# A change to a kernel

A Trainium2 kernel in raw Bass. Each change is traced through the code before it is run; then its result is given, and at the end why.

## The inputs

The reference program's inputs, by name, type and shape:

~~~text
L0_attn_a_hidden_states: float32 [4, 256, 512]
L0_attn_a_w_attn: float32 [512, 1536]
L0_attn_a_b_attn: float32 [1536]
L0_attn_a_w_proj: float32 [512, 512]
L0_attn_a_b_proj: float32 [512]
L0_attn_b_w_gate: float32 [1376, 512]
L0_attn_b_w_up: float32 [1376, 512]
L0_attn_b_w_down: float32 [512, 1376]
L0_ffn_gate_w: float32 [513, 3]
L0_ffn_gate_b: float32 [3]
L0_ffn_w1: float32 [3, 512, 512]
L0_ffn_b1: float32 [3, 512]
L0_ffn_w2: float32 [3, 512, 512]
L0_ffn_b2: float32 [3, 512]
~~~

## The kernel

This version passes the check below. Parts that the changes do not touch are left out, as marked.

~~~python
from contextlib import ExitStack
from typing import NamedTuple
import numpy as np
import concourse.bass as bass
from concourse import mybir
F32 = mybir.dt.float32
F32R = mybir.dt.float32r
BF16 = mybir.dt.bfloat16
U16 = mybir.dt.uint16
I32 = mybir.dt.int32
ALU = mybir.AluOpType
ACT = mybir.ActivationFunctionType
AX = mybir.AxisListType
P = 128
# ... lines 15 to 23 left out
    def __init__(self, sem, per, base=0):
        self.sem, self.per, self.base = sem, per, base
# ... lines 26 to 29 left out
def need(eng, signal, step, k):
    if signal.count(step, k) > 0:
        eng.wait_ge(signal.sem, signal.count(step, k))
# ... lines 33 to 111 left out
    HD = D // H
    turned = np.arange(D).reshape(2, H // 2, HD).transpose(0, 2, 1).reshape(D)
    return np.concatenate([turned, D + turned, 2 * D + np.arange(D)])
def build(nc, x_in, w_attn, b_attn, w_proj, b_proj, w_gate, w_up, w_down,
          gate_w, gate_b, w1_in, b1_in, w2_in, b2_in, k_alibi, q_alibi, out):
    B, S, D = x_in.shape
    H = k_alibi.shape[1]
    HD = D // H
    KC = D // P
    T = B * S // P
    TB = S // P
    E = w1_in.shape[0]
    I = w_gate.shape[1]
    IC = (I + P - 1) // P
    IM = I // D * D
    IT = I - IM
    G = 4
    NG = H // G
    HT = D // P
# ... lines 131 to 133 left out
    SCALE = 1.0 / HD
    KEEP = I - I // 2
    BITS = 31
    AIM = KEEP - LADDER // 2
    VISION = int(S * 0.3)
    GROUPS = ((0, B - 2), (B - 2, B))
    assert TB == 2 and D == 512 and B >= 4
    with ExitStack() as ctx:
        def sem(name):
            return ctx.enter_context(nc.semaphore(name))
        def sig(name, per):
            return Signal(sem(name), per)
        SIZE = {F32: 4, F32R: 4, I32: 4, BF16: 2, U16: 2}
        at = [32 * ((nc.sbuf_base + 31) // 32)]
        def sb(name, shape, dt, offset=None):
            n = SIZE[dt]
            for s in shape[1:]:
                n *= s
            if offset is None:
                offset = at[0]
                at[0] += 32 * ((n + 31) // 32)
                assert at[0] <= nc.sbuf_usable_end, (name, at[0])
            assert offset + n <= nc.sbuf_usable_end, (name, offset + n)
            return nc.alloc_sbuf_tensor_at(name, shape, dt, offset=offset)
        x_sb = sb("x_sb", [P, T, D], F32)
        ident = sb("ident", [P, P], F32)
# ... lines 160 to 182 left out
        b2_at = at[0]
# ... lines 184 to 190 left out
        coef = sb("coef", [P, T, E], F32)
# ... lines 192 to 218 left out
        H_AT = G_AT + W
        assert arena + H_AT + W <= nc.sbuf_usable_end, arena + H_AT + W - nc.sbuf_usable_end
# ... lines 221 to 227 stand in the diff
        wproj_at = at[0]
# ... lines 229 to 231 left out
        rowsT_hi = sb("rowsT_hi", [P, KC, S], F32R)
        rowsT_lo = sb("rowsT_lo", [P, KC, S], F32R)
# ... lines 234 to 252 left out
        rstd = sb("rstd", [P, TB], F32)
# ... lines 254 to 260 stand in the diff
                    sb(name + "_hi", shape, F32R, arena + high_at))
# ... lines 262 to 265 left out
        at[0] = arena + FFN_AT
# ... lines 267 to 275 left out
        at[0] = past_hT
# ... lines 277 to 295 left out
        at[0] = arena + H_AT + MAIN
# ... lines 297 to 299 left out
        at[0] = arena + W + MAIN
# ... lines 301 to 310 left out
        ps = ctx.enter_context(nc.psum_tensor("ps", [P, 8, 512], F32))
        x_first, x_next, x_rest = sem("x_first"), sem("x_next"), sem("x_rest")
        wqkv_in = [sem(f"wqkv_in{n}") for n in range(3)]
# ... lines 314 to 322 stand in the diff
        hT_ps = sig("hT_ps", TB)
        hT_ok = sig("hT_ok", TB)
# ... lines 325 to 332 stand in the diff
        part2 = sig("part2", 4)
        part3 = sig("part3", 4)
        cuts_out = [sig(f"cuts_out{half}", 16 * 2) for half in range(2)]
        SCATTERS = 2 * len(TERMS)
        scat = [sig(f"scat{half}", 16 * SCATTERS) for half in range(2)]
        GHALF = NG // 2
        s_ps = sig("s_ps", NG)
        max_ok = sig("max_ok", 2 * NG)
# ... lines 341 to 354 left out
        y_ps = sig("y_ps", TB)
# ... lines 356 to 359 left out
        group = GroupSignals(scaled=sig("route_scaled", 2), sums=sig("route_sums", 1), taken=sig("route_taken", 1),
                             shifted=sig("route_shifted", 1), exp=sig("route_exp", 1), rank=sig("route_rank", 1),
                             coef=sig("route_coef", 1))
# ... lines 363 to 365 left out
        ffn1 = FFNSignals(row=sig("ffn_row", 1), hT_ps=sig("ffn_hT_ps", 1), hT=sig("ffn_hT", 1),
                          hT_low=sig("ffn_hT_low", 1), pre=sig("ffn_pre", 2), fun=sig("ffn_fun", 4),
                          mix=sig("ffn_mix", 5), aT_ps=sig("ffn_aT_ps", 2), aT=sig("ffn_aT", 2),
                          aT_low=sig("ffn_aT_low", 2), y_ps=sig("ffn_y_ps", 1), y_add=sig("ffn_y_add", 1),
                          b2_add=sig("ffn_b2_add", E))
        ffn2 = ffn1.later(T)
        SLOW = 1 + 4 * BITS + 6
        mlp = MLPSignals(row=sig("mlp_row", 1), hT_ps=sig("mlp_hT_ps", 1), hT=sig("mlp_hT", 2),
                         hT_low=sig("mlp_hT_low", 1), gate=sig("mlp_gate", 1), up=sig("mlp_up", 1),
# ... lines 375 to 377 left out
                         y_ps=sig("mlp_y_ps", 1), y_add=sig("mlp_y_add", 1))
# ... lines 379 to 390 left out
        work = [ps[:, 6, :], ps[:, 7, :]]
        first_rows = [ps[:, 0, :], ps[:, 1, :]]
        maxima_bank = ps[:, 2, :].bitcast(BF16)
        HT_BANK, Y_BANK, AT_BANK = 6, 7, (4, 5)
        FIRST_HT_BANK = 5
        PROD_BANK = (6, 7, 6)
        CHECK_BANK = 7
# ... lines 398 to 405 stand in the diff
            for t, term in enumerate(TERMS):
                eng.dma_start(stack[t:TROWS:len(TERMS), hs, :],
                              cuts[side, half, term[side]].rearrange("(d h) t -> d h t", d=HD)
                              ).then_inc(scat[half].sem, 16)
# ... lines 410 to 415 left out
        def _(sp):
            sp.dma_start(x_sb[:, 0:TB, :], x_v[:, 0:TB, :]).then_inc(x_first, 16)
            def load_part(n):
# ... lines 419 to 432 stand in the diff
            sp.dma_start(bias_cuts.rearrange("i (p n) -> p i n", p=P), bias_parts[:, :, :]).then_inc(bias_out, 16)
            sp.wait_ge(bias_out, 16)
            sp.wait_ge(bias_zero, 2)
# ... lines 436 to 438 left out
                             bias_cuts[i:i + 1, D:]).then_inc(bias_rows, 16)
# ... lines 440 to 446 stand in the diff
            def gather(b, half, sides=range(2)):
                need(sp, sT_ps, b - 1, (half + 1) * GHALF)
                need(sp, cuts_out[half], b, 16 * 2)
                for side in sides:
                    send_rows(sp, b, half, side)
# ... lines 452 to 464 left out
            write_cuts(0, 1)
            gather(0, 0, (0,))
            gather(0, 1, (0,))
            sp.dma_start(x_sb[:, 2 * TB:T, :], x_v[:, 2 * TB:T, :]).then_inc(x_rest, 16)
            sp.dma_start(gate_row[:, :], gate_w.rearrange("d e -> (d e)").partition_broadcast(P)).then_inc(gate_in, 16)
# ... lines 470 to 480 stand in the diff
            need(sp, v_ps, B - 1, TB)
            load_experts(w1_in, w1_first[0], w1_here, (2,))
            send_maxima(B - 1)
            need(sp, v_out, B - 1, TB)
            sp.dma_start(b2_row[:, :, :].rearrange("p e n -> p (e n)"),
                         b2_in.rearrange("e n -> (e n)").partition_broadcast(P)).then_inc(b2_here, 16)
# ... lines 487 to 495 left out
            need(sp, mlp.gate, T - 1, 1)
            load_experts(w1_in, w1_second[0], w1_here, range(E))
            need(sp, mlp.up, T - 1, 1)
# ... lines 499 to 504 stand in the diff
        def _(pool):
            nc.gpsimd.memset(ident[:, :], 0.0).then_inc(ident_ok, 1)
            nc.gpsimd.memset(neg_half[:, :], -0.5).then_inc(ident_ok, 1)
            pool.wait_ge(ident_ok, 2)
            nc.gpsimd.affine_select(out=ident[:, :], in_=ident[:, :], compare_op=ALU.not_equal, fill=1.0,
                                    base=0, pattern=[[-1, P]], channel_multiplier=1).then_inc(ident_ok, 1)
            nc.gpsimd.memset(ones16[:, :], 1.0).then_inc(ident_ok, 1)
            def constants():
# ... lines 513 to 533 left out
                nc.gpsimd.tensor_tensor(text[:, :], ones32[:, :], vision[:, :], ALU.subtract).then_inc(consts, 1)
# ... lines 535 to 538 left out
            def ln(b):
                need(pool, stat, b, 2 * TB)
                nc.gpsimd.tensor_scalar(spread[:, :], moments[:, :, 1], EPS, None, ALU.add).then_inc(rstd_ok.sem, 1)
# ... lines 542 to 551 stand in the diff
            def norm_rstd(norm, t):
                need(pool, norm.stat, t, 2)
                need(pool, norm.rstd, t - 1, 3)
                nc.gpsimd.tensor_scalar(ln_spread[:, :], ln_moments[:, t, 1:2], EPS, None,
                                        ALU.add).then_inc(norm.rstd.sem, 1)
# ... lines 557 to 562 left out
            def scale_route(norm, route, k):
                first, last = GROUPS[k]
# ... lines 565 to 573 left out
            def weight_low(weight, w_high, w_low, use, e):
                need(pool, w_high, use, e + 1)
                raw, low, high = weight
                for c in range(KC):
                    last = nc.gpsimd.tensor_tensor(low[:, e, c], raw[:, e, c], high[:, e, c].bitcast(F32),
# ... lines 579 to 619 left out
        def _(act):
            def turned_rows(b):
                for j in range(TB):
                    need(act, hT_ps, b, j + 1)
                    nc.scalar.copy(rowsT_hi[:, :, j * P:(j + 1) * P],
                                   row_banks(b)[j].rearrange("p (c t) -> p c t", c=KC)).then_inc(hT_ok.sem, 1)
            def turned_heads(b):
                for j in range(TB):
                    bank = work[1 - j] if b < B - 1 else work[j]
                    need(act, oT_ps, b, j + 1)
# ... lines 630 to 636 stand in the diff
                               maxima_bank[0:MAX_PARTS * H, 0:S]).then_inc(nmT_ok.sem, 1)
# ... lines 638 to 651 stand in the diff
                    nc.scalar.activation(abs_junk[:, :], gate_v[:, 0:D, e], ACT.Copy,
                                         accum_out=gate_sum[:, e:e + 1]).then_inc(gate_ok, 1)
                    act.wait_ge(gate_ok, e + 1)
                nc.scalar.mul(gate_mean[:, :], gate_sum[:, :], -1.0 / D).then_inc(gate_ok, 1)
                act.wait_ge(gate_ok, E + 1)
                for e in range(E):
                    nc.scalar.activation(gate_v[:, 0:D, e], gate_v[:, 0:D, e], ACT.Identity,
                                         bias=gate_mean[:, e:e + 1]).then_inc(gate_ok, 1)
# ... lines 660 to 681 left out
            def normal_row(norm, n, done):
                need(act, norm.rstd, n, 3)
                nc.scalar.activation(h_cur[:, n % 2, :], x_sb[:, n, :], ACT.Identity, scale=ln_rstd[:, n:n + 1],
                                     bias=ln_shift[:, n:n + 1]).then_inc(done.sem, 1)
# ... lines 686 to 706 left out
                nc.scalar.activation(tiny[:, 10, 0:n], tiny[:, 0, 0:n], ACT.Exp).then_inc(group.exp.sem, 1)
# ... lines 708 to 723 stand in the diff
            turned_rows(1)
            need(act, cuts_out[1], 0, 16 * 2)
            send_rows(act, 0, 1, 1)
            for b in range(B - 1):
                if b == 1:
                    act.wait_ge(wproj_in, 16)
                    nc.scalar.copy(wproj_hi[:, :, :], wproj_raw[:, :, :]).then_inc(wproj_high, 1)
                if b >= 1:
                    turned_heads(b - 1)
                    turned_rows(b + 1)
# ... lines 734 to 747 stand in the diff
            for e in range(E):
# ... lines 749 to 855 left out
        def _(dve):
            def ln_moments_of(b):
                for j in range(TB):
                    nc.vector.bn_stats(stats[:, j, :], x_sb[:, b * TB + j, :]).then_inc(stat.sem, 1)
# ... lines 860 to 862 left out
            def ln_rows(b):
                need(dve, rstd_ok, b, 2)
                need(dve, hT_ps, b - 1, TB)
# ... lines 866 to 879 stand in the diff
                nc.vector.tensor_tensor(rowsT_lo[:, :, at_j], row_banks(b)[j].rearrange("p (c t) -> p c t", c=KC),
                                        rowsT_hi[:, :, at_j].bitcast(F32), ALU.subtract).then_inc(hT_low.sem, 1)
            def turned_heads_low(b, j):
                bank = work[1 - j] if b < B - 1 else work[j]
                need(dve, oT_ok, b, j + 1)
                nc.vector.tensor_tensor(oT_lo[:, j], bank.rearrange("p (c t) -> p c t", c=KC),
# ... lines 886 to 893 stand in the diff
                                        ALU.subtract).then_inc(wproj_low, 1)
# ... lines 895 to 910 stand in the diff
                    sl = slot[g % 2]
                    nc.vector.tensor_reduce(nmax[:, 0, g * G:(g + 1) * G],
                                            sl[:, 0, :].rearrange("p (h k) -> p h k", h=G),
                                            AX.X, ALU.max, negate=True).then_inc(max_ok.sem, 1)
                    nc.vector.tensor_reduce(nmax[:, 1, g * G:(g + 1) * G],
                                            sl[:, 1:3, :].rearrange("p s (h k) -> p (s h) k", h=2),
                                            AX.X, ALU.max, negate=True).then_inc(max_ok.sem, 1)
# ... lines 918 to 973 left out
            def x_plus(b, j):
                need(dve, y_ps, b, j + 1)
                x = x_sb[:, b * TB + j, :]
                nc.vector.tensor_tensor(x, work[j], x, ALU.add).then_inc(x_add.sem, 1)
# ... lines 978 to 992 left out
            def cut_biases():
# ... lines 994 to 1001 left out
                nc.vector.tensor_tensor(bias_parts[:, 2, :], bias_rest[:, :], bias_parts[:, 1, :],
                                        ALU.subtract).then_inc(bias_cut, 1)
            nc.vector.memset(bias1[0:65, :, :], 0.0).then_inc(bias_zero, 1)
            nc.vector.memset(bias_proj[0:65, :], 0.0).then_inc(bias_zero, 1)
# ... lines 1006 to 1008 left out
            attention_low(0)
            for j in range(TB):
# ... lines 1011 to 1039 stand in the diff
                elif g == 1:
                    turned_heads_low(b - 1, 0)
                    if b == 1:
                        projection_low()
                elif g == 2:
                    turned_heads_low(b - 1, 1)
                    value(b, 1)
                elif g == 3:
# ... lines 1048 to 1068 stand in the diff
                def __init__(self, route, k, bank, column):
                    self.route, self.group = route, route.groups[k]
                    self.first, self.last = GROUPS[k]
                    self.nb = self.last - self.first
                    self.t0, self.t1 = self.first * TB, self.last * TB
# ... lines 1074 to 1176 left out
            def last(g):
# ... lines 1178 to 1197 left out
            def mix(ffn, route, n, s):
# ... lines 1199 to 1202 left out
                if s == 0:
# ... lines 1204 to 1206 left out
                    nc.vector.scalar_tensor_tensor(out=act_tok[:, i, 0, :], in0=first, scalar=coef[:, n, 0:1],
                                                   in1=second, op0=ALU.mult, op1=ALU.add).then_inc(ffn.mix.sem, 1)
                else:
                    nc.vector.scalar_tensor_tensor(out=second, in0=second, scalar=1.0, in1=ps[:, 2 * i + 1, :],
                                                   op0=ALU.add, op1=ALU.mult).then_inc(ffn.mix.sem, 1)
                    nc.vector.tensor_scalar(first, first, coef_mid[:, 1, n:n + 1], None, ALU.mult
                                            ).then_inc(ffn.mix.sem, 1)
# ... lines 1214 to 1230 stand in the diff
                router = Router(route, 1, HT_BANK, 0)
                for n in range(1, T + 2):
# ... lines 1233 to 1240 left out
                    if n <= T:
                        mix(ffn, route, n - 1, 1)
                    if n == 1:
                        weights()
                    if n <= 2:
                        logit_rows(route, T - 3 + n)
# ... lines 1247 to 1253 stand in the diff
                    elif n == 4:
                        router.weights()
                        router.middle_weights()
                    if n < T:
                        mix(ffn, route, n, 0)
# ... lines 1259 to 1273 left out
            def search(n):
# ... lines 1275 to 1279 left out
                rows, size = size_rows(n)
# ... lines 1281 to 1353 left out
            def mlp_add(n):
                need(dve, mlp.y_ps, n, 1)
                x = x_sb[:, n, :]
                nc.vector.tensor_tensor(x, ps[:, Y_BANK, :], x, ALU.add).then_inc(mlp.y_add.sem, 1)
                need(dve, mlp.y_add, n, 1)
                norm_stats(norm4, n)
# ... lines 1360 to 1374 left out
            for c in range(KC):
                nc.vector.tensor_copy(wu_hi[:, c], wu_raw[:, c]).then_inc(wu_high, 1)
                dve.wait_ge(wu_high, c + 1)
                nc.vector.tensor_tensor(wu_lo[:, c], wu_raw[:, c], wu_hi[:, c].bitcast(F32),
                                        ALU.subtract).then_inc(wu_low, 1)
# ... lines 1380 to 1386 stand in the diff
                keep_mask(n, router.take_sums if n == T - 3 else None)
                product(n)
                keep_product(n)
                if n == T - 2:
                    for e in range(1, E):
# ... lines 1392 to 1397 stand in the diff
                    router.scores()
                    router.ranks()
                elif n == T - 2:
# ... lines 1401 to 1407 left out
        def _(pe):
            def turn_rows(b):
                need(pe, h_ok, b, TB)
                for j in range(TB):
                    if b >= 1:
                        need(pe, v_out, b - 1, j + 1)
                    if b >= 2 and j == 0:
                        need(pe, oT_low, b - 2, TB)
                    for c in range(KC):
# ... lines 1417 to 1472 stand in the diff
                        nc.tensor.matmul(work[j], heads[:, j, c, :], weight[:, c, :],
                                         start=(i == 0 and c == 0), stop=False)
                nc.tensor.matmul(work[j], ones16[0:65, :], bias_proj[0:65, :],
                                 start=False, stop=True).then_inc(y_ps.sem, 1)
# ... lines 1477 to 1503 left out
            def scores_t(b, g):
# ... lines 1505 to 1516 stand in the diff
                                 start=True, stop=False, skip_group_check=True)
# ... lines 1518 to 1598 left out
            def ffn_back(ffn, w2, use, m):
# ... lines 1600 to 1613 left out
                for k, (s, signal, a, part) in enumerate(products):
# ... lines 1615 to 1617 left out
                    for c in range(KC):
                        last = nc.tensor.matmul(ps[:, Y_BANK, :], a[:, s, c, :], part[:, e[s], c, :],
# ... lines 1620 to 1640 left out
            def attend(b):
                need(pe, nm_in, b, nm_in.per)
                need(pe, v_out, b, TB)
                for g in range(NG + 2):
                    if g < NG:
# ... lines 1646 to 1648 left out
                    if 1 <= g <= NG:
# ... lines 1650 to 1656 stand in the diff
                        scores(b + 1, 0)
                    if g >= 2:
                        back(b, g - 2)
                    if g == NG and b == B - 1:
# ... lines 1661 to 1691 stand in the diff
                value(b, 0)
                scores(b, 1)
                pe.wait_ge(norm_ok.sem, norm_ok.count(b - 1, NG))
                turn_heads(b - 1, 0, work[1])
                scores(b, 2)
                pe.wait_ge(v_out.sem, v_out.count(b, 1))
                turn_heads(b - 1, 1, work[0])
                value(b, 1)
                scores(b, 3)
# ... lines 1701 to 1720 stand in the diff
            pe.wait_ge(norm_ok.sem, norm_ok.count(B - 2, NG))
            turn_heads(B - 2, 0, work[1])
            scores(B - 1, 2)
            pe.wait_ge(v_out.sem, v_out.count(B - 1, 1))
            turn_heads(B - 2, 1, work[0])
# ... lines 1726 to 1745 left out
            def wide(first_bank, n, high, low, end, q):
                row_high, row_low, row_whole = turned(n)
                if q * D < IM:
                    at_q = slice(q * D, (q + 1) * D)
                    products = [(row_high, high), (row_high, low), (row_low, high)]
                    for k, (a, part) in enumerate(products):
                        for c in range(KC):
                            last = nc.tensor.matmul(ps[:, first_bank + q, :], a[:, c, :], part[:, c, at_q],
                                                    start=(k == 0 and c == 0), stop=(k == 2 and c == KC - 1))
                else:
                    for c in range(KC):
                        last = nc.tensor.matmul(ps[:, first_bank + q, 0:IT], row_whole[:, c, :], end[:, c, :],
# ... lines 1758 to 1766 left out
            def gate(n, qs):
                need(pe, mlp.hT, n, 2)
                need(pe, mlp.hT_low, n, 1)
                need(pe, mlp.silu, n - 1, 1)
                for q in qs:
                    last = wide(0, n, wg_hi, wg_lo, wg_end, q)
                if qs[-1] == QS - 1:
                    last.then_inc(mlp.gate.sem, 1)
# ... lines 1775 to 1788 left out
            def down(n):
                need(pe, mlp.prod, n, 1)
                need(pe, mlp.hT, min(n + 3, T - 1), 2)
                for k in range(3):
                    if k == 2:
                        need(pe, mlp.prodT, n, 1)
                    for c in range(4 * k, min(4 * k + 4, IC)):
                        m = min(P, I - c * P)
                        last = nc.tensor.transpose(ps[0:m, PROD_BANK[k], (c - 4 * k) * P:(c - 4 * k + 1) * P],
                                                   mlp_prod[:, c * P:c * P + m], ident[:, :])
                    last.then_inc(mlp.prodT_ps.sem, 1)
                for c in range(IC):
# ... lines 1801 to 1807 left out
                    last = nc.tensor.matmul(ps[:, Y_BANK, :], prodT[0:m, c, :], wdT[0:m, c, :],
# ... lines 1809 to 1821 left out
            for n in range(T):
                if n == T - 1:
                    ffn_turn(ffn2, 0, HT_BANK)
                up(n)
# ... lines 1826 to 1835 stand in the diff
                    need(pe, route2.groups[0].taken, 0, 1)
                if n == T - 1:
                    ffn_front(ffn2, route2, w1_second, 1, 0)
# ... lines 1839 to 1842 left out
_INS = ["L0_attn_a_hidden_states", "L0_attn_a_w_attn", "L0_attn_a_b_attn", "L0_attn_a_w_proj", "L0_attn_a_b_proj",
        "L0_attn_b_w_gate", "L0_attn_b_w_up", "L0_attn_b_w_down", "L0_ffn_gate_w", "L0_ffn_gate_b",
        "L0_ffn_w1", "L0_ffn_b1", "L0_ffn_w2", "L0_ffn_b2"]
_TURNED = ("L0_attn_b_w_gate", "L0_attn_b_w_up", "L0_attn_b_w_down")
def kernel(**inputs):
# ... lines 1848 to 1850 left out
    arrays = {f"in_{name}": np.ascontiguousarray(inputs[name].T if name in _TURNED else inputs[name])
              for name in _INS}
    B, S, D = arrays["in_" + _INS[0]].shape
    H = 32
# ... lines 1855 to 1860 stand in the diff
    build(nc, *args, out)
    r = run_bass_kernel_spmd(nc, [arrays], core_ids=[0])
    return r.results[0]["out"]
~~~

## The check

Each version is built for the chip and then run in the instruction-level simulator with its race detector on. The run must end, and the outputs must be finite and agree with the reference within bounds. A version can fail by a data race, a semaphore race, a deadlock, NaN or inf, wrong values, a read of memory that it has not written, or a refusal by the build. The simulator fills memory that was never written with NaN and refuses most reads of bytes that still belong to an earlier tile. The race detector takes semaphore waits and drains, with what follows from them, as order. Queue order serves between TensorE's matmuls and transposes, except in the row-tile case below; on another engine it does not order a compute instruction's write after an earlier compute instruction's read, whatever the distance. It also counts as data races, when nothing orders them, two engines on one PSUM bank and 32-partition quadrant, reads included; two matmuls from different row tiles of one tiling mode into one bank and quadrant; and two Pool instructions in which different Q7 cores both read or both write the same 16 partitions, the cores being counted from each operand's start partition. A wait on an engine's compute instruction covers its earlier compute instructions. Most reads of SBUF or PSUM bytes last written under another tensor's name are refused, padding included.

## Change 1, to the kernel above

~~~diff
--- before.py
+++ after.py
@@ -221,7 +221,8 @@
         wqkv_at = at[0]
         wqkv_raw = sb("wqkv_raw", [P, 3, KC, D], F32)
         wqkv_lo = sb("wqkv_lo", [P, 3, KC, D], F32R, wqkv_at)
-        qk_tok = sb("qk_tok", [P, TB, 2 * D], F32)
+        qk_bias = sb("qk_bias", [P, 2, HT], F32)
+        at[0] = wqkv_at + 3 * 4 * KC * D + 4 * TB * 2 * D
         parts = sb("parts", [P, 2, 2, 3, HT // 2, S], BF16)
         resid = sb("resid", [P, 2, 2 * S], F32)
         assert at[0] == arena + LATE
@@ -254,7 +255,7 @@
         assert at[0] <= arena + H_AT, (at[0] - arena, H_AT)
         wqkv_hi = sb("wqkv_hi", [P, 3, KC, D], F32R, arena + H_AT)
         oT_hi = sb("oT_hi", [P, TB, KC, P], F32R, arena + H_AT + W)
-        bias_qkv = sb("bias_qkv", [P, 3, D], F32, b2_at)
+        bias_v = sb("bias_v", [P, D], F32, b2_at)
         def split_weight(name, low_at, high_at):
             shape = [P, E, KC, D]
             return (sb(name + "_raw", shape, F32, arena + low_at), sb(name + "_lo", shape, F32R, arena + low_at),
@@ -314,9 +315,9 @@
         wproj_in, alibi_in, bias_in = sem("wproj_in"), sem("alibi_in"), sem("bias_in")
         consts, ident_ok, bits_set = sem("consts"), sem("ident_ok"), sem("bits_set")
         ranks_set, gate_ok = sem("ranks_set"), sem("gate_ok")
-        bias_cut, bias_zero, bias_scaled = sem("bias_cut"), sem("bias_zero"), sem("bias_scaled")
+        bias_cut, bias_zero, qk_bias_scaled = sem("bias_cut"), sem("bias_zero"), sem("qk_bias_scaled")
         bias_out, bias_rows = sem("bias_out"), sem("bias_rows")
-        bias_qkv_in = sem("bias_qkv_in")
+        qk_bias_in, bias_v_in = sem("qk_bias_in"), sem("bias_v_in")
         stat = sig("stat", 2 * TB)
         rstd_ok = sig("rstd_ok", 2)
         h_ok = sig("h_ok", TB)
@@ -325,8 +326,7 @@
         hT_low = sig("hT_low", TB)
         wqkv_high, wqkv_low = sem("wqkv_high"), sem("wqkv_low")
         wproj_high, wproj_low = sem("wproj_high"), sem("wproj_low")
-        q_ps, k_ps, v_ps = (sig(f"{n}_ps", TB) for n in "qkv")
-        q_out, k_out, v_out = (sig(f"{n}_out", TB) for n in "qkv")
+        v_ps, v_out = sig("v_ps", TB), sig("v_out", TB)
         tr_ps = sig("tr_ps", 4)
         part1 = sig("part1", 4)
         res1 = sig("res1", 4)
@@ -398,8 +398,12 @@
         gate_ps = ps[:, 0:3, :].rearrange("p b n -> p (b n)")[:, 0:I]
         up_ps = ps[:, 3:6, :].rearrange("p b n -> p (b n)")[:, 0:I]
         check_ps = ps[0:1, CHECK_BANK, 0:1]
+        def turned_order(b):
+            return (0, 2, 1, 3) if b == 0 else (0, 1, 2, 3)
+        def place(b, f):
+            return turned_order(b).index(f)
         def turn_bank(b, f):
-            return ps[:, (2, 3, 4, 5)[f] if b == 0 else (0, 1, 3, 4)[f], :]
+            return ps[:, 2 + f, :] if b == 0 else work[f % 2]
         def send_rows(eng, b, half, side):
             stack = (qst, kst)[side]
             hs = slice(half * H // 2, (half + 1) * H // 2)
@@ -419,14 +423,14 @@
                 sp.dma_start(wqkv_raw[:, n], w_attn[:, n * D:(n + 1) * D].rearrange("(c p) n -> p c n", p=P)
                              ).then_inc(wqkv_in[n], 16)
             load_part(0)
-            sp.dma_start(bias_qkv[:, :, :].rearrange("p a n -> p (a n)"),
-                         b_attn.partition_broadcast(P)).then_inc(bias_qkv_in, 16)
+            sp.dma_start(qk_bias[:, :, :], b_attn[0:2 * D].rearrange("(p s m) -> p s m", s=2, p=P)).then_inc(qk_bias_in, 16)
             load_part(1)
             sp.dma_start(bias_cols[0:D // NBIAS, :], b_proj.rearrange("(p n) -> p n", n=NBIAS)).then_inc(bias_in, 16)
             sp.dma_start(bias_cols[D // NBIAS:P, :], b1_in.rearrange("e (p n) -> (e p) n", n=NBIAS)
                          ).then_inc(bias_in, 16)
             sp.dma_start(x_sb[:, TB:2 * TB, :], x_v[:, TB:2 * TB, :]).then_inc(x_next, 16)
             load_part(2)
+            sp.dma_start(bias_v[:, :], b_attn[2 * D:3 * D].partition_broadcast(P)).then_inc(bias_v_in, 16)
             sp.dma_start(kst[TROWS:MROWS, :, :].bitcast(U16), k_alibi).then_inc(alibi_in, 16)
             sp.dma_start(qst[TROWS:SROWS, :, :].bitcast(U16), q_alibi).then_inc(alibi_in, 16)
             sp.wait_ge(bias_cut, 4)
@@ -440,7 +444,7 @@
             def write_cuts(b, half):
                 need(sp, scat[half], b - 1, scat[half].per)
                 for side in range(2):
-                    need(sp, part3, b, 2 * half + side + 1)
+                    need(sp, part3, b, place(b, 2 * half + side) + 1)
                     sp.dma_start(cuts[side, half].rearrange("m (g p) t -> p (m g) t", p=P),
                                  parts[:, side, half].rearrange("p m g t -> p (m g) t")
                                  ).then_inc(cuts_out[half].sem, 16)
@@ -470,11 +474,11 @@
             sp.dma_start(gate_bias[:, :], gate_b.partition_broadcast(P)).then_inc(gate_in, 16)
             sp.dma_start(wproj_raw[:, :, :], w_proj.rearrange("(c p) n -> p c n", p=P)).then_inc(wproj_in, 16)
             for b in range(B - 1):
+                write_cuts(b + 1, 0)
                 send_maxima(b)
-                write_cuts(b + 1, 0)
                 write_cuts(b + 1, 1)
                 if b + 1 == B - 1:
-                    need(sp, k_ps, B - 1, TB)
+                    need(sp, tr_ps, B - 1, 4)
                     load_experts(w1_in, w1_first[0], w1_here, (0, 1))
                 gather(b + 1, 0)
                 gather(b + 1, 1)
@@ -499,6 +503,7 @@
             load_experts(w2_in, w2_second[0], w2_here, range(E))
             for n in range(T):
                 need(sp, ffn2.b2_add, n, E)
+                need(sp, ffn2.y_add, n, 1)
                 sp.dma_start(out_v[:, n, :], x_sb[:, n, :]).then_inc(out_done, 16)
             sp.wait_ge(out_done, 16 * T)
         @block.gpsimd
@@ -542,10 +547,10 @@
                 need(pool, rstd_ok, b, 1)
                 nc.gpsimd.tensor_tensor(rstd[:, :], spread[:, :], neg_half[:, :], ALU.pow).then_inc(rstd_ok.sem, 1)
             def cut(b):
-                for f in range(4):
+                for k, f in enumerate(turned_order(b)):
                     side, pair = f % 2, f // 2
-                    need(pool, part2, b, f + 1)
-                    r = resid[:, f % 2, :].rearrange("p (h t) -> p h t", h=2)
+                    need(pool, part2, b, k + 1)
+                    r = resid[:, k % 2, :].rearrange("p (h t) -> p h t", h=2)
                     nc.gpsimd.tensor_tensor(parts[:, side, pair, 2, :, :], r,
                                             parts[:, side, pair, 1, :, :], ALU.subtract
                                             ).then_inc(part3.sem, 1)
@@ -630,7 +635,7 @@
                     nc.scalar.copy(oT_hi[:, j], bank.rearrange("p (c t) -> p c t", c=KC)).then_inc(oT_ok.sem, 1)
             def attention_high(n):
                 act.wait_ge(wqkv_in[n], 16)
-                nc.scalar.copy(wqkv_hi[:, n], wqkv_raw[:, n]).then_inc(wqkv_high, 1)
+                nc.scalar.mul(wqkv_hi[:, n], wqkv_raw[:, n], SCALE if n == 0 else 1.0).then_inc(wqkv_high, 1)
             def maxima(b):
                 need(act, nmT_ps, b, 1)
                 nc.scalar.copy(nmaxT[0:MAX_PARTS * H, :],
@@ -638,14 +643,18 @@
             def first_part(b, f):
                 side, pair = f % 2, f // 2
                 need(act, cuts_out[pair], b - 1, 16 * 2)
-                need(act, tr_ps, b, f + 1)
-                nc.scalar.copy(parts[:, side, pair, 0, :, :],
-                               turn_bank(b, f).rearrange("p (h t) -> p h t", h=2)).then_inc(part1.sem, 1)
+                need(act, tr_ps, b, place(b, f) + 1)
+                if b == 0 and f == 0:
+                    act.wait_ge(qk_bias_scaled, 1)
+                for i in range(2):
+                    last = nc.scalar.activation(parts[:, side, pair, 0, i, :], turn_bank(b, f)[:, i * S:(i + 1) * S],
+                                                ACT.Identity, bias=qk_bias[:, side, 2 * pair + i:2 * pair + i + 1])
+                last.then_inc(part1.sem, 1)
             def second_part(b, f):
-                side, pair = f % 2, f // 2
-                need(act, res1, b, f + 1)
-                nc.scalar.copy(parts[:, side, pair, 1, :, :],
-                               resid[:, f % 2, :].rearrange("p (h t) -> p h t", h=2)).then_inc(part2.sem, 1)
+                k = place(b, f)
+                need(act, res1, b, k + 1)
+                nc.scalar.copy(parts[:, f % 2, f // 2, 1, :, :],
+                               resid[:, k % 2, :].rearrange("p (h t) -> p h t", h=2)).then_inc(part2.sem, 1)
             def gate_means():
                 act.wait_ge(gate_in, 32)
                 for e in range(E):
@@ -708,16 +717,16 @@
             attention_high(0)
             turned_rows(0)
             attention_high(1)
-            act.wait_ge(bias_qkv_in, 16)
-            nc.scalar.mul(bias_qkv[:, 0, :], bias_qkv[:, 0, :], SCALE).then_inc(bias_scaled, 1)
+            act.wait_ge(qk_bias_in, 16)
+            nc.scalar.mul(qk_bias[:, 0, :], qk_bias[:, 0, :], SCALE).then_inc(qk_bias_scaled, 1)
             attention_high(2)
             first_part(0, 0)
-            first_part(0, 1)
             second_part(0, 0)
             first_part(0, 2)
+            second_part(0, 2)
+            first_part(0, 1)
             second_part(0, 1)
             first_part(0, 3)
-            second_part(0, 2)
             second_part(0, 3)
             need(act, cuts_out[0], 0, 16 * 2)
             send_rows(act, 0, 0, 1)
@@ -734,14 +743,19 @@
                 if b == 1:
                     gate_means()
                 first_part(b + 1, 0)
+                second_part(b + 1, 0)
+                first_part(b + 1, 1)
+                second_part(b + 1, 1)
+                first_part(b + 1, 2)
+                if b == 0:
+                    second_part(1, 2)
+                first_part(b + 1, 3)
+                if b == 0:
+                    second_part(1, 3)
                 maxima(b)
-                first_part(b + 1, 1)
-                for f in range(2):
-                    second_part(b + 1, f)
-                for f in range(2, 4):
-                    first_part(b + 1, f)
-                for f in range(2, 4):
-                    second_part(b + 1, f)
+                if b >= 1:
+                    second_part(b + 1, 2)
+                    second_part(b + 1, 3)
                 attend(b)
             turned_heads(B - 2)
             need(act, v_out, B - 1, TB)
@@ -866,14 +880,6 @@
                 for j in range(TB):
                     nc.vector.tensor_scalar(h_sb[:, j, :], x_sb[:, b * TB + j, :], moments[:, j, 0:1],
                                             rstd[:, j:j + 1], ALU.subtract, ALU.mult).then_inc(h_ok.sem, 1)
-            def query(b, j):
-                need(dve, q_ps, b, j + 1)
-                nc.vector.scalar_tensor_tensor(out=qk_tok[:, j, 0:D], in0=work[0], scalar=SCALE, in1=bias_qkv[:, 0, :],
-                                               op0=ALU.mult, op1=ALU.add).then_inc(q_out.sem, 1)
-            def key(b, j):
-                need(dve, k_ps, b, j + 1)
-                nc.vector.tensor_tensor(qk_tok[:, j, D:2 * D], work[1], bias_qkv[:, 1, :], ALU.add
-                                        ).then_inc(k_out.sem, 1)
             def turned_rows_low(b, j):
                 need(dve, hT_ok, b, j + 1)
                 at_j = slice(j * P, (j + 1) * P)
@@ -886,8 +892,9 @@
                                         oT_hi[:, j].bitcast(F32), ALU.subtract).then_inc(oT_low.sem, 1)
             def attention_low(n):
                 dve.wait_ge(wqkv_high, n + 1)
-                nc.vector.tensor_tensor(wqkv_lo[:, n], wqkv_raw[:, n], wqkv_hi[:, n].bitcast(F32),
-                                        ALU.subtract).then_inc(wqkv_low, 1)
+                nc.vector.scalar_tensor_tensor(out=wqkv_lo[:, n], in0=wqkv_raw[:, n], scalar=SCALE if n == 0 else 1.0,
+                                               in1=wqkv_hi[:, n].bitcast(F32), op0=ALU.mult, op1=ALU.subtract
+                                               ).then_inc(wqkv_low, 1)
             def projection_low():
                 dve.wait_ge(wproj_high, 1)
                 nc.vector.tensor_tensor(wproj_lo[:, :, :], wproj_raw[:, :, :], wproj_hi[:, :, :].bitcast(F32),
@@ -895,16 +902,20 @@
             def value(b, j):
                 need(dve, v_ps, b, j + 1)
                 nc.vector.tensor_tensor(v_ones[:, j, :, 0:HD], work[j].rearrange("p (h d) -> p h d", d=HD),
-                                        bias_qkv[:, 2, :].rearrange("p (h d) -> p h d", d=HD), ALU.add
+                                        bias_v[:, :].rearrange("p (h d) -> p h d", d=HD), ALU.add
                                         ).then_inc(v_out.sem, 1)
             def residue(b, f):
                 side, pair = f % 2, f // 2
-                need(dve, part1, b, f + 1)
-                if f >= 2:
-                    need(dve, part3, b, f - 1)
-                nc.vector.tensor_tensor(resid[:, f % 2, :].rearrange("p (h t) -> p h t", h=2),
-                                        turn_bank(b, f).rearrange("p (h t) -> p h t", h=2),
-                                        parts[:, side, pair, 0, :, :], ALU.subtract).then_inc(res1.sem, 1)
+                k = place(b, f)
+                need(dve, part1, b, k + 1)
+                if k >= 2:
+                    need(dve, part3, b, k - 1)
+                for i in range(2):
+                    last = nc.vector.scalar_tensor_tensor(
+                        out=resid[:, k % 2, i * S:(i + 1) * S], in0=turn_bank(b, f)[:, i * S:(i + 1) * S],
+                        scalar=qk_bias[:, side, 2 * pair + i:2 * pair + i + 1], in1=parts[:, side, pair, 0, i, :],
+                        op0=ALU.add, op1=ALU.subtract)
+                last.then_inc(res1.sem, 1)
             def maxima(b, between):
                 for g in range(NG):
                     need(dve, s_ps, b, g + 1)
@@ -1011,29 +1022,29 @@
                 turned_rows_low(0, j)
             cut_biases()
             attention_low(1)
-            dve.wait_ge(bias_qkv_in, 16)
-            dve.wait_ge(bias_scaled, 1)
-            query(0, 0)
-            attention_low(2)
-            key(0, 0)
-            query(0, 1)
+            dve.wait_ge(qk_bias_scaled, 1)
+            residue(0, 0)
             dve.wait_ge(x_next, 16)
             ln_moments_of(1)
-            key(0, 1)
-            for f in range(4):
-                residue(0, f)
+            attention_low(2)
+            residue(0, 2)
             ln_rows(1)
+            residue(0, 1)
+            residue(0, 3)
+            dve.wait_ge(bias_v_in, 16)
             for j in range(TB):
                 value(0, j)
             for j in range(TB):
                 turned_rows_low(1, j)
-            query(1, 0)
+            residue(1, 0)
             dve.wait_ge(ranks_set, 3 * E)
             def early(g):
                 if g == 0:
-                    key(1, 0)
+                    residue(1, 1)
                 elif g == 2:
-                    query(1, 1)
+                    residue(1, 2)
+                elif g == 4:
+                    residue(1, 3)
             def steady(b, g):
                 if g == 0:
                     value(b, 0)
@@ -1048,21 +1059,16 @@
                     for j in range(TB):
                         turned_rows_low(b + 1, j)
                 elif g == 5:
-                    query(b + 1, 0)
-                    key(b + 1, 0)
+                    residue(b + 1, 0)
                 elif g == 6:
-                    query(b + 1, 1)
+                    residue(b + 1, 1)
             for b in range(B - 1):
                 maxima(b, early if b == 0 else lambda g: steady(b, g))
-                key(b + 1, TB - 1)
-                residue(b + 1, 0)
-                residue(b + 1, 1)
                 if b >= 1:
-                    x_plus(b - 1, 0)
-                residue(b + 1, 2)
-                residue(b + 1, 3)
-                if b >= 1:
-                    x_plus(b - 1, 1)
+                    residue(b + 1, 2)
+                    residue(b + 1, 3)
+                    for j in range(TB):
+                        x_plus(b - 1, j)
                 attend(b)
             links = [0]
             class Router:
@@ -1214,17 +1220,32 @@
                     need(dve, ffn.mix, n, 4)
                     nc.vector.scalar_tensor_tensor(out=act_tok[:, i, 1, :], in0=second, scalar=coef_half[:, n:n + 1],
                                                    in1=first, op0=ALU.mult, op1=ALU.add).then_inc(ffn.mix.sem, 1)
-            def finish(ffn, n, after):
-                need(dve, ffn.y_ps, n, 1)
+            def second_bias(ffn, route, n):
+                x = x_sb[:, n, :]
                 if n == 0:
                     dve.wait_ge(b2_here, 16)
-                x = x_sb[:, n, :]
-                nc.vector.tensor_tensor(x, ps[:, Y_BANK, :], x, ALU.add).then_inc(ffn.y_add.sem, 1)
-                need(dve, ffn.y_add, n, 1)
+                if n < T - 1:
+                    need(dve, ffn.y_add, n, 1)
+                else:
+                    need(dve, ffn.row, n, 1)
+                    need(dve, route.mag, n, 1)
+                    need(dve, route.groups[1].coef, 0, 1)
                 for e in range(E):
+                    if e >= 1:
+                        need(dve, ffn.b2_add, n, e)
                     nc.vector.scalar_tensor_tensor(out=x, in0=b2_row[:, e, :], scalar=coef[:, n, e:e + 1], in1=x,
                                                    op0=ALU.mult, op1=ALU.add).then_inc(ffn.b2_add.sem, 1)
-                    need(dve, ffn.b2_add, n, e + 1)
+            def finish(ffn, route, n, after):
+                x = x_sb[:, n, :]
+                need(dve, ffn.y_ps, n, 1)
+                if n == T - 1:
+                    need(dve, ffn.b2_add, n, E)
+                nc.vector.tensor_tensor(x, ps[:, Y_BANK, :], x, ALU.add).then_inc(ffn.y_add.sem, 1)
+                if n < T - 1:
+                    second_bias(ffn, route, n)
+                    need(dve, ffn.b2_add, n, E)
+                else:
+                    need(dve, ffn.y_add, n, 1)
                 if after is not None:
                     norm_stats(after, n)
             def ffn_dve(ffn, route, after, weights, ending):
@@ -1247,7 +1268,9 @@
                     if n >= T:
                         ending(n)
                     if n >= 2:
-                        finish(ffn, n - 2, after)
+                        finish(ffn, route, n - 2, after)
+                    if n == T:
+                        second_bias(ffn, route, T - 1)
                     if n == 3:
                         router.scores()
                         router.ranks()
@@ -1380,7 +1403,7 @@
             router = Router(route2, 0, CHECK_BANK, 8)
             search(0)
             for n in range(T):
-                if n >= 1:
+                if 1 <= n < T - 1:
                     mlp_add(n - 1)
                 if n == T - 1:
                     ffn_low(ffn2, 0, HT_BANK)
@@ -1392,6 +1415,8 @@
                         weight_low(w1_second, w1_high, w1_low, 1, e)
                 if n + 1 < T:
                     search(n + 1)
+                if n == T - 2:
+                    mlp_add(n)
                 if 1 <= n < T - 1:
                     logit_rows(route2, n - 1)
                 if n == T - 3:
@@ -1417,56 +1442,46 @@
                         m = nc.tensor.transpose(row_banks(b)[j][:, c * P:(c + 1) * P],
                                                 h_sb[:, j, c * P:(c + 1) * P], ident[:, :])
                     m.then_inc(hT_ps.sem, 1)
-            def project(b, n, j, bank):
-                at_j = slice(j * P, (j + 1) * P)
-                products = [(hT_ok, wqkv_high, rowsT_hi, wqkv_hi), (hT_ok, wqkv_low, rowsT_hi, wqkv_lo),
-                            (hT_low, wqkv_high, rowsT_lo, wqkv_hi)]
-                for i, (rows_there, weight_there, rows, weight) in enumerate(products):
-                    need(pe, rows_there, b, j + 1)
-                    if b == 0 and j == 0:
-                        pe.wait_ge(weight_there, n + 1)
-                    for c in range(KC):
-                        last = nc.tensor.matmul(bank, rows[:, c, at_j], weight[:, n, c, :],
-                                                start=(i == 0 and c == 0), stop=(i == 2 and c == KC - 1))
-                last.then_inc((q_ps, k_ps, v_ps)[n].sem, 1)
-            def query(b, j):
-                if j == 0 and b >= 1:
-                    need(pe, hT_low, b, 1)
-                elif j >= 1:
-                    need(pe, q_out, b, j)
-                project(b, 0, j, work[0])
-            def key(b, j):
-                if j == 0 and b >= 1:
-                    need(pe, hT_low, b, 2)
-                elif j >= 1:
-                    need(pe, k_out, b, j)
-                project(b, 1, j, work[1])
+            projections = [(hT_ok, wqkv_high, rowsT_hi, wqkv_hi), (hT_ok, wqkv_low, rowsT_hi, wqkv_lo),
+                           (hT_low, wqkv_high, rowsT_lo, wqkv_hi)]
             def value(b, j):
                 if b >= 1 and j == 0:
                     need(pe, norm_ok, b - 1, NG - 1)
                 elif b >= 1:
                     need(pe, oT_low, b - 1, 1)
-                project(b, 2, j, work[j])
-            def turn(b, f):
+                at_j = slice(j * P, (j + 1) * P)
+                for i, (rows_there, weight_there, rows, weight) in enumerate(projections):
+                    need(pe, rows_there, b, j + 1)
+                    if b == 0 and j == 0:
+                        pe.wait_ge(weight_there, 3)
+                    for c in range(KC):
+                        last = nc.tensor.matmul(work[j], rows[:, c, at_j], weight[:, 2, c, :],
+                                                start=(i == 0 and c == 0), stop=(i == 2 and c == KC - 1))
+                last.then_inc(v_ps.sem, 1)
+            def turned_part(b, f):
                 side, pair = f % 2, f // 2
-                if f == 0:
-                    need(pe, q_out, b, TB)
-                elif f == 1:
-                    need(pe, k_out, b, TB)
-                if f % 2 == 0:
-                    need(pe, max_ok, b - 1, 2 * NG - (2, 0)[f // 2])
-                for i in range(2):
-                    for j in range(TB):
-                        m = nc.tensor.transpose(
-                            turn_bank(b, f)[:, i * S + j * P:i * S + (j + 1) * P],
-                            qk_tok[:, j, side * D + (2 * pair + i) * P:side * D + (2 * pair + i + 1) * P],
-                            ident[:, :])
-                m.then_inc(tr_ps.sem, 1)
+                if b >= 1 and f >= 2:
+                    need(pe, res1, b, f - 1)
+                elif b >= 1:
+                    need(pe, hT_low, b, f + 1)
+                for m in range(2):
+                    columns = slice((2 * pair + m) * P, (2 * pair + m + 1) * P)
+                    for i, (rows_there, weight_there, rows, weight) in enumerate(projections):
+                        need(pe, rows_there, b, TB)
+                        if b == 0:
+                            pe.wait_ge(weight_there, side + 1)
+                        for c in range(KC):
+                            last = nc.tensor.matmul(turn_bank(b, f)[:, m * S:(m + 1) * S], weight[:, side, c, columns],
+                                                    rows[:, c, :], start=(i == 0 and c == 0),
+                                                    stop=(i == 2 and c == KC - 1))
+                last.then_inc(tr_ps.sem, 1)
             def turn_heads(b, j, bank):
                 for c in range(KC):
                     m = nc.tensor.transpose(bank[:, c * P:(c + 1) * P], o_tok[:, j, c * P:(c + 1) * P], ident[:, :])
                 m.then_inc(oT_ps.sem, 1)
             def project_heads(b, j):
+                if b < B - 2:
+                    need(pe, res1, b + 2, j + 3)
                 need(pe, oT_low, b, j + 1)
                 for i, (heads, weight) in enumerate(((oT_hi, wproj_hi), (oT_hi, wproj_lo), (oT_lo, wproj_hi))):
                     for c in range(KC):
@@ -1505,12 +1520,8 @@
                 sl = slot[g % 2]
                 if g == 0:
                     need(pe, nmT_ok, b, 1)
-                    if b < B - 1:
-                        need(pe, res1, b + 1, 2)
                 elif g == 1:
                     need(pe, max_ok, b, 2 * NG)
-                    if b < B - 1:
-                        need(pe, res1, b + 1, 4)
                 else:
                     need(pe, exp_ok, b, g - 1)
                 nc.tensor.matmul(sl[:, 0, :].rearrange("p (h k) -> p h k", h=G), ident16[:, :], diagonal(maskT, G),
@@ -1650,7 +1661,9 @@
                         n = g - 1
                         if n >= 2:
                             need(pe, norm_ok, b, n - 1)
-                        elif b >= 1:
+                        elif b == 0:
+                            need(pe, res1, 1, n + 3)
+                        else:
                             need(pe, x_add, b - 1, n + 1)
                         weigh(b, n)
                     if g == NG + 1 and b < B - 1:
@@ -1661,31 +1674,25 @@
                         ffn_turn(ffn1, 0, FIRST_HT_BANK)
             pe.wait_ge(ident_ok, 4)
             turn_rows(0)
-            for j in range(TB):
-                query(0, j)
-                key(0, j)
-            pe.wait_ge(consts, 11)
-            for f in range(4):
-                turn(0, f)
+            for f in turned_order(0):
+                turned_part(0, f)
             for j in range(TB):
                 value(0, j)
             turn_rows(1)
-            query(1, 0)
+            turned_part(1, 0)
             pe.wait_ge(alibi_in, 32)
+            pe.wait_ge(consts, 11)
             scores(0, 0)
-            key(1, 0)
+            turned_part(1, 1)
             scores(0, 1)
             scores(0, 2)
-            query(1, 1)
+            turned_part(1, 2)
             scores(0, 3)
             scores(0, 4)
+            turned_part(1, 3)
             for g in (5, 6, 7):
                 scores(0, g)
-            key(1, 1)
-            turn(1, 0)
             maxima(0)
-            for f in (1, 2, 3):
-                turn(1, f)
             attend(0)
             pe.wait_ge(bias_rows, 96)
             for b in range(1, B - 1):
@@ -1701,20 +1708,16 @@
                 turn_rows(b + 1)
                 scores(b, 4)
                 scores(b, 5)
-                query(b + 1, 0)
-                key(b + 1, 0)
+                turned_part(b + 1, 0)
                 scores(b, 6)
-                query(b + 1, 1)
+                turned_part(b + 1, 1)
                 scores(b, 7)
-                key(b + 1, 1)
-                turn(b + 1, 0)
+                turned_part(b + 1, 2)
+                turned_part(b + 1, 3)
                 maxima(b)
-                turn(b + 1, 1)
                 if b == 1:
                     pe.wait_ge(wproj_low, 1)
                 project_heads(b - 1, 0)
-                turn(b + 1, 2)
-                turn(b + 1, 3)
                 attend(b)
             value(B - 1, 0)
             scores(B - 1, 1)
@@ -1826,10 +1829,10 @@
                 if n + 3 < T:
                     turn_row(n + 3)
                 if n == 0:
-                    gate(2, range(QS - 1))
+                    gate(2, (0,))
                     need(pe, ffn1.y_add, T - 1, 1)
                     check(0)
-                    gate(2, (QS - 1,))
+                    gate(2, range(1, QS))
                 elif n + 2 < T:
                     gate(n + 2, range(QS))
                 if n == T - 3:
@@ -1855,6 +1858,8 @@
     arrays["k_alibi"], arrays["q_alibi"] = alibi_rows(H, S)
     for name in ("L0_attn_a_w_attn", "L0_attn_a_b_attn"):
         arrays["in_" + name] = np.ascontiguousarray(arrays["in_" + name][..., attention_columns(H, D)])
+    bias = arrays["in_L0_attn_a_b_attn"]
+    arrays["in_L0_attn_a_b_attn"] = np.concatenate([bias[:2 * D].reshape(-1, P).T.reshape(-1), bias[2 * D:]])
     args = [nc.dram_tensor(n, a.shape, mybir.dt.from_np(a.dtype), kind="ExternalInput").ap()
             for n, a in arrays.items()]
     out = nc.dram_tensor("out", (B, S, D), F32, kind="ExternalOutput").ap()
~~~

### Trace

1. Hunks in order.
- `qk_tok` goes; `qk_bias` [P,2,4] takes its start and `at[0]` is set by hand.
- `bias_qkv` becomes `bias_v` at `b2_at`.
- Semaphores are renamed; `q_ps/k_ps/q_out/k_out` go.
- `turned_order` and `place` are new, and `turn_bank` changes (banks 2..5 for b=0, `work`, banks 6/7, later).
- SP: new bias loads, `write_cuts` waits by `place`, `write_cuts(b+1,0)` moves before `send_maxima`, `tr_ps` replaces `k_ps`, and output also waits `y_add`.
- Pool: `cut` follows `turned_order`.
- ACT: scaled weight, biased `first_part`, reordered parts.
- DVE: `query`/`key` go, `attention_low` and `residue` change, and the early/steady schedule moves.
- FFN: `second_bias` is split from `finish`; `mlp_add(T-2)` comes earlier.
- PE: `turned_part` replaces project and transpose; waits move in `project_heads`, `scores_t`, `attend`; the gate pieces are split at n=0.
- Host: the bias is rearranged.

2. Space and layout. `wqkv_raw` is 3·4·4·512 = 24576 bytes, equal to `3 * 4 * KC * D`. The old `qk_tok` was 2·1024·4 = 8192, equal to `4 * TB * 2 * D`. So `parts` stays put and the assert on `LATE` holds. The host gives value `bias[(s*4+m)*128+p]` at (p,s,m), and the DMA reads `(p s m)`. `columns` is block `2*pair+m`, and both readers use `2 * pair + i`. The layouts agree.

3. Are values preserved? HD=16, SCALE=1/16. `wqkv_hi` holds scaled q; `wqkv_lo` is raw·SCALE − hi by `op0=ALU.mult, op1=ALU.subtract`; q bias is scaled by ACT. `turned_part` gives weightᵀ·rows: 128 features by 256 tokens at `m*S`, the layout that the transposes gave. The second half's `start=True` clears bits over the whole bank, but the first half has finished its three products; the Trainium skill's PSUM page says that bits, not data, are cleared. No sum is lost.

4. Operand legality. `first_part` is an ACT read of PSUM with a [P,1] fp32 bias. `residue` has one PSUM tensor input, one SBUF bf16 input and an SBUF scalar. Stationary is 128×128, moving 128×256, output 1 KiB in one bank. All are legal.

5. First reads of the biases. ACT waits `qk_bias_in`, scales and increments `qk_bias_scaled`; `first_part(0,0)` waits for it, as does DVE before `residue(0,0)`. The k half is covered by the same DMA wait. DVE waits `bias_v_in` before `value`; `b2_row` overwrites it only after `need(sp, v_out, B - 1, TB)`.

6. b=0 by hand. Order is 0,2,1,3, so places are f0→0, f2→1, f1→2, f3→3. `write_cuts(0,0)` waits part3 ≥1 and ≥3; half 1 waits 2 and 4. `residue(0,1)` (k=2) reuses resid slot 0 and waits part3 1, Pool's read of k=0; `residue(0,3)` waits 2. ACT's second reads are ordered because part2 precedes part3. PE weight waits are `side + 1`, met by `attention_low(0)`, `attention_low(1)`.

7. Can b=0 lock up? DVE runs `residue(0,0)`, moments of 1, `attention_low(2)`, `residue(0,2)`, `ln_rows(1)`, `residue(0,1)`. `ln_rows(1)` needs Pool's `ln(1)`. Were Pool to run all of `cut(0)` before `ln(1)`, part2 3 would need `residue(0,1)` and a cycle would form. With `ln(1)` first there is none, since `stat` is issued after only `residue(0,0)`. The Pool call order lies in lines 579 to 619, left out. This stays an open risk.

8. Resid reuse across batches, k<2. `residue(1,1)` overwrites slot 1, last read by Pool at b=0, k=3. It waits part1(1,2); ACT had earlier passed `need(act, cuts_out[1], 0, 16 * 2)`, which follows part3 4. For a middle trip, `residue(2,0)` at g=5 overwrites slot 0, last read at b=1, k=2. Its own part1 implies, through ACT's wait for cuts_out[0], part3 2. The question is whether scores cover it: `residue(2,0)` follows `need(dve, s_ps, b, g + 1)` for g=5, whose scores consume the half-1 rows of b=1, gathered after cuts_out[1]. The `scores` wait itself is in left-out lines, but data must arrive through `scat[1]`, behind part3 4. That orders it.

9. Banks 6/7 for b≥1. `turned_part(b,0/1)` waits hT_low 1/2, when the row bank is drained. `(b,2)` waits res1 1 and `(b,3)` waits res1 2: ACT's read precedes DVE's through part1. Next writers: `weigh(0,n)` waits `res1, 1, n + 3`; `project_heads(b-1,j)` waits `res1, b + 2, j + 3` in its own numbering, so 3 and 4 of the new batch. For b'=B-2 no wait is needed, as B-3 already waited. The removed `max_ok` and `scores_t` waits guarded banks 0,1,3,4, now unused by turning.
At b=0 banks 2..5 pass to scores only after `turn_rows(1)` waits v_out(0), which follows every `residue(0,*)` on DVE.

10. Loop at b=0. PE's `turned_part(1,2)` needs res1 1, made before maxima. DVE g=2 `residue(1,2)` needs tr_ps 3, behind scores(0,2), which needs slot 0 drained at g=0. Part3 1 follows `second_part(1,0)`. g=4 `residue(1,3)` needs tr_ps 4, behind scores(0,4), drained at g=2. ACT places `second_part(1,2)` before `first_part(1,3)`; PE does not wait on it. `maxima(0)` comes after. No cycle appears.

11. Middle b. DVE g=5 and g=6 take residues 0,1; PE then issues parts 2,3, `maxima(b)`, `project_heads(b-1,0)`. ACT's `maxima(b)` follows `first_part(b+1,3)`, whose tr_ps precedes PE's maxima. Residues 2,3 need part3 1,2 from `second_part` 0,1, both earlier on ACT. SP's `write_cuts(b+1,0)` needs part3 2 only, so `send_maxima(b)` is not held by halves ACT does later. The last trip loads experts after tr_ps 4; `qk_bias` lies past the 24576 weight bytes. Expert offsets are left out.

12. Row buffers. `turn_rows(b+1)` is after every use of rowsT(b) on PE (parts earlier, `value(b,1)` just before), so hT_ps orders ACT's and, through hT_ok, DVE's overwrites.

13. FFN. For n<T-1: y_add, then b2 with `need(dve, ffn.b2_add, n, e)` between additions, then wait E. For T-1 the bias comes first, at n==T, after row, mag and coef; `finish` waits b2_add E, then adds, then waits y_add. The output waits both. Coef was issued at n==4, so there is no late dependency.

14. MLP. Top-of-loop adds cover 0..T-3; T-2 is added at n=T-2 after `search(T-1)`. Its y_ps needs prod(T-2), already issued, and `mlp.hT, T-1`. `weight_low` also precedes it. Gate pieces (0,) then 1..QS-1 cover each once, and the increment stays on the last. Lines between PE's `gate` and `down` are left out.

15. Weighing. No printed line gives a fault. The riskiest new access is the turning into banks 6/7, closed by `need(pe, res1, b, f - 1)` and `need(pe, res1, b + 2, j + 3)`. The residual risks are Pool's order of `ln(1)` and `cut(0)` and left-out aliases of the old `qk_tok` bytes. The forecast is a pass.

Verdict before the run: it passes the check (chance of passing: 73 in 100).

### Result

The version passed the check. It also gave the right result on a Trainium2 chip.

## Why change 1 passed

A near version failed with a data race:

~~~text
PsumBankConflict: PSUM bank conflict (core 0): PE WRITE(ps) and the earlier DVE READ(ps) both use PSUM bank 6, partitions 0-31, and nothing orders them: the earlier instruction is DVE instruction #34 and engine PE is only synchronized with DVE instructions through #33.
Prior Instruction I-1759 : DVE TensorTensor wait:S[hT_ok]>=3 out=[dt.float32r@rowsT_lo_111_set:[[1024, 128], [256, 4], [1, 128]]] in=[dt.float32@ps_set+3072:[[4096, 128], [1, 512]], dt.float32@rowsT_hi_110_set:[[1024, 128], [256, 4], [1, 128]]] op=AluOpType.subtract  update:S[hT_low]++1
[cut]
~~~

From that version to this one:

~~~diff
--- before.py
+++ after.py
@@ -1463,4 +1463,6 @@
                 if b >= 1 and f >= 2:
                     need(pe, res1, b, f - 1)
+                elif b >= 1:
+                    need(pe, hT_low, b, f + 1)
                 for m in range(2):
                     columns = slice((2 * pair + m) * P, (2 * pair + m + 1) * P)
~~~

The weakest place is the first write into the bank that holds the turned rows. For b=1 the message's DVE read, `ps_set+3072`, starts at 3072/512 = bank 6. Its wait `hT_ok>=3` and its output `rowsT_lo` identify `turned_rows_low(1, 0)`. `turned_part(1, 0)` writes the same bank, since `turn_bank` returns `work[f % 2]` and `work[0]` is `ps[:, 6, :]`.

The near version lacked `elif b >= 1: need(pe, hT_low, b, f + 1)`. Its first product waits only for `hT_ok`, an ACT signal; `hT_low` is waited for only at the third product, after bank 6 has been written. The PE instruction is not named, so the pair is likely that first matmul; the message says PE was synchronized with DVE only through #33, and the read is #34.

The added line asks `hT_low` for count 3 before bank 6 and 4 before bank 7, so each DVE read is finished. In the original kernel `query` and `key` carried the same waits, `need(pe, hT_low, b, 1)` and `need(pe, hT_low, b, 2)`. The deciding rule, that two engines on one bank and quadrant must be ordered, comes from the message and the Trainium skill's PSUM page, which describes a hardware collision.

The trace in hindsight. The forecast was right. Step 9 decided it: `(b,0/1)` waits hT_low 1/2, "when the row bank is drained", which is the very line the near version lacks. Step 15 credited only the two `res1` waits, which guard later uses of banks 6 and 7. Steps 7, 8, 11 and 14 rested partly on left-out lines: Pool's order of `ln(1)` and `cut(0)`, the wait in `scores`, the expert offsets, the PE lines between `gate` and `down`. The pass settles for the simulator the doubt about Pool's order and about other names over the old `qk_tok` bytes. The chip gave the right result.

To carry over. When a matmul is moved into a PSUM bank that another engine still reads, check that a wait on that reader stands before the first product; one that guards only a later product comes too late.
